# A change to a kernel

A Trainium2 kernel in raw Bass. Each change is traced through the code before it is run; then its result is given, and at the end why.

## The inputs

From the reference program:

~~~python
kernel_name = 'mk_conv_attn_hybrid_d2_conv_nhwc256_8cb289'
~~~

The reference program's inputs, by name, type and shape:

~~~text
x: float32 [8, 32, 32, 256]
L0_conv_conv_w: float32 [3, 3, 256, 192]
L0_conv_conv_b: float32 [192]
L0_conv_qkv_w: float32 [256, 192]
L0_conv_qkv_b: float32 [192]
L0_conv_attn_w: float32 [64, 64]
L0_conv_attn_b: float32 [64]
L0_conv_key_rel_w: float32 [63, 8]
L0_conv_key_rel_h: float32 [63, 8]
L1_attn_W_q: float32 [256, 128]
L1_attn_W_k: float32 [256, 128]
L1_attn_W_v: float32 [256, 128]
L1_attn_W_o: float32 [128, 256]
L1_attn_b_o: float32 [256]
L1_ffn_Wr: float32 [256, 8]
L1_ffn_br: float32 [8]
L1_ffn_W1: float32 [8, 256, 512]
L1_ffn_b1: float32 [8, 512]
L1_ffn_W2: float32 [8, 512, 256]
L1_ffn_b2: float32 [8, 256]
L1_ffn_gamma: float32 [256]
L1_ffn_beta: float32 [256]
~~~

## The kernel

This version passes the check below. Parts that the changes do not touch are left out, as marked.

~~~python
import concourse.bass as bass
from concourse import mybir
from contextlib import ExitStack
f32 = mybir.dt.float32
f32r = mybir.dt.float32r
ALU = mybir.AluOpType
ACT = mybir.ActivationFunctionType
AX = mybir.AxisListType
P = 128
B, H, W, C = 8, 32, 32, 256
TOK = H * W
TT = TOK // P
KC = C // P
NH, DH = 8, 8
DK = NH * DH
CONV_OUT = C - DK
TAPS = 9
HP, WP = H + 2, W + 2
HALF = TOK // 2
GROUPS = 2
HG = NH // GROUPS
REL = 2 * W - 1
GN_SIZE = 8
U = 128
E, F, TOPK = 8, 512, 2
FC = F // P
FIRST = B // 2
def bits(ap):
    return ap.bitcast(f32)
def make_identity(nc, pool, ident, made):
    nc.gpsimd.memset(ident, 0.0)
    pool.drain()
    nc.gpsimd.affine_select(out=ident, in_=ident, compare_op=ALU.not_equal, fill=1.0, base=0,
                            pattern=[[-1, P]], channel_multiplier=1).then_inc(made, 1)
def newton(nc, dve, rstd, var, tmp):
    nc.vector.tensor_tensor(tmp, rstd, rstd, ALU.mult)
    dve.drain()
    nc.vector.tensor_tensor(tmp, tmp, var, ALU.mult)
    dve.drain()
    nc.vector.tensor_scalar(tmp, tmp, -0.5, 1.5, ALU.mult, ALU.add)
# ... lines 41 to 47 stand in the diff
        ident = sb("c_ident", [P, P])
        gavg = sb("c_gavg", [P, P])
        fold = sb("c_fold", [P, DK])
        w_st = bits(hl[:]).rearrange("p a b n -> p (a b n)")[:, 0:KC * TAPS * CONV_OUT].rearrange(
            "p (k t o) -> p k t o", k=KC, t=TAPS)
# ... lines 53 to 71 left out
        st6 = sb("c_st6", [P, KC, 2, 6])
# ... lines 73 to 78 left out
        rstd = sb("c_rstd", [P, KC])
        tmp = sb("c_tmp", [P, KC])
# ... lines 81 to 84 left out
        vT = sb("c_vT", [P, TOK])
        va = sb("c_va", [P, TT, NH, 32])
        acc = [ctx.enter_context(nc.psum_tensor(f"c_acc{i}", [P, HALF], f32)) for i in range(4)]
        wide = [ctx.enter_context(nc.psum_tensor(f"c_wide{i}", [P, TOK], f32)) for i in range(2)]
        w_loaded, w_split, consts = sem("c_w_loaded"), sem("c_w_split"), sem("c_consts")
        w0_high, w0_split = [sem(f"c_w0_high{k}") for k in range(KC)], sem("c_w0_split")
        kr_loaded, rows_loaded, masks = sem("c_kr_loaded"), sem("c_rows_loaded"), sem("c_masks")
        x_loaded, x_turned, xT_ready = sem("c_x_loaded"), sem("c_x_turned"), sem("c_xT_ready")
# ... lines 93 to 102 left out
        UNITS = [("kq", 0), ("conv0", 0), ("kq", 1), ("conv0", 1), ("v", 0), ("conv1", 0), ("v", 1), ("conv1", 1)]
# ... lines 104 to 108 left out
        before = lambda b: FIRST * len(UNITS) + (b - FIRST) * len(UNITS_REL) if later(b) else b * len(UNITS)
# ... lines 110 to 128 left out
        with nc.Block() as block:
# ... lines 130 to 384 left out
            def _(pe):
                def turn(p, first=False):
# ... lines 387 to 437 left out
                def image(b, s, prefetch):
# ... lines 439 to 450 left out
                    for t in range(TT):
                        m = nc.tensor.matmul(wide[1][:, t * DK:(t + 1) * DK], vT[:, t * P:(t + 1) * P], fold[:],
                                             start=True, stop=True)
                    m.then_inc(va_turned, 1)
                for free in unit_read:
                    pe.sem_inc(free, 1)
                pe.sem_inc(va_turned, 1)
                pe.wait_ge(consts, 2)
                turn(0, first=True)
# ... lines 460 to 466 stand in the diff
    ROW_Q = 2 * W + H
    ROW_M = ROW_Q + 3 * DH
    with ExitStack() as ctx:
        sb = lambda name, shape, dt=f32: ctx.enter_context(nc.sbuf_tensor(name, shape, dt))
        sem = lambda name: ctx.enter_context(nc.semaphore(name))
        ident = sb("a_ident", [P, P])
        ones_hot = sb("a_ones_hot", [P, HALF])
        qf = [sb(f"a_qf{i}", [P, HG, 2, TOK], f32r) for i in range(BUFS - 1)]
        qf.append(q_all[:].rearrange("p (h a) n -> p h a n", a=2))
        kf = [sb(f"a_kf{i}", [P, HG, TOK], f32r) for i in range(BUFS - 1)]
# ... lines 477 to 482 left out
        max_loaded = [sem(f"a_max_loaded{h}") for h in range(HG)]
# ... lines 484 to 486 left out
        out_ready, out_stored = sem("a_out_s"), sem("a_out_stored")
# ... lines 488 to 503 left out
        def all_groups(eng, period):
            steps = (NG - 3) // BUFS
# ... lines 506 to 542 left out
        def first_pass_maxima(dve, n, whole, only=None):
# ... lines 544 to 562 left out
        def first_pass(pe, n, j, whole, s, half, va_after=0):
# ... lines 564 to 574 left out
        LAST = B - FIRST
        RELS = [(wh, g) for g in range(GROUPS) for wh in range(2)]
# ... lines 577 to 584 left out
        rel_stored = [sem(f"a_rel_stored{r}") for r in range(len(RELS))]
# ... lines 586 to 589 left out
        with (nc.sbuf_tensor("a_hl", [P, 2, LAST, TOK], f32r) as own_hl, nc.psum_tensor("a_rel0", [P, 4, LAST, W], f32) as r0,
              nc.psum_tensor("a_rel1", [P, 4, LAST, W], f32) as r1, nc.psum_tensor("a_rel2", [P, 4, LAST, W], f32) as r2,
              nc.psum_tensor("a_rel3", [P, 4, LAST, W], f32) as r3, nc.Block() as block):
# ... lines 593 to 595 left out
            def _(sp):
                load_queries(sp, 0, 0)
                sp.wait_ge(built[0], 1)
                load_keys(sp, 0, 0)
                sp.wait_ge(first_stored, 32 * len(RELS))
                load_queries(sp, 1, 1)
                sp.wait_ge(built[1], 1)
                load_keys(sp, 1, 1)
                for r, (wh, g) in enumerate(RELS):
                    sp.wait_ge(rel_lo, RU * (r + 1))
                    for part in range(2):
                        sp.dma_start(rel_d[FIRST:B, g, wh, part].rearrange("b p n -> p b n"), bits(hl[r % 2][:, part])).then_inc(rel_stored[r], 16)
                maxima(sp, 0, 0, True)
                for stored in rel_stored:
                    sp.wait_ge(stored, 32)
            @block.gpsimd
            def _(pool):
                nc.gpsimd.memset(ones_hot[:], 0.0)
                pool.drain()
                xs, ys = [[0, H // 2], [-1, W]], [[-1, H // 2], [0, W]]
                for base, pattern in ((ROW_W[0], xs), (ROW_W[1], xs), (ROW_H[0], ys), (ROW_H[1], ys), (ROW_M, [[0, HALF]])):
                    nc.gpsimd.affine_select(out=ones_hot[:], in_=ones_hot[:], compare_op=ALU.not_equal, fill=1.0, base=-base,
                                            pattern=pattern, channel_multiplier=1)
                    pool.drain()
                nc.gpsimd.sem_inc(made, 1)
                make_identity(nc, pool, ident[:], made)
            @block.scalar
            def _(act):
                for r, (wh, g) in enumerate(RELS):
                    if r == 1:
                        act.wait_ge(made, 1)
                        for h in range(HG):
                            last = nc.scalar.activation(kf[1][:, h].rearrange("p (a n) -> p a n", a=2), both_halves, ACT.Copy)
                        last.then_inc(built[1], 1)
                        act.wait_ge(first_stored, 32 * len(RELS))
                    elif r:
                        act.wait_ge(rel_stored[r - 2], 32)
                    for n in range(RU):
                        act.wait_ge(rel_done, r * RU + n + 1)
                        nc.scalar.activation(rel_target(hl[r % 2][:, 0], wh, n), rel_ps[n % BANKS][:], ACT.Copy).then_inc(rel_hi, 1)
            @block.vector
            def _(dve):
                dve.wait_ge(made, 1)
                for h in range(HG):
                    last = nc.vector.tensor_copy(kf[0][:, h].rearrange("p (a n) -> p a n", a=2), both_halves)
                last.then_inc(built[0], 1)
                for what, i, n in order:
                    if what == "rel":
                        dve.wait_ge(rel_hi, i * RU + n + 1)
                        wh = RELS[i][0]
                        nc.vector.tensor_tensor(rel_target(hl[i % 2][:, 1], wh, n), rel_ps[n % BANKS][:],
                                                rel_target(bits(hl[i % 2][:, 0]), wh, n), ALU.subtract).then_inc(rel_lo, 1)
                    elif what == "logits":
                        logits_max(dve, 0, n, 0, n)
                    else:
                        first_pass_maxima(dve, 0, True, i)
            @block.tensor
            def _(pe):
                for what, i, n in order:
                    if what == "rel":
# ... lines 656 to 658 left out
                        for j in range(4):
                            c = 4 * n + j
                            q = q_all[:, FIRST:B, c::W] if wh == 0 else q_all[:, FIRST:B, c * W:(c + 1) * W]
                            for k, bdp in enumerate((bd_hi, bd_lo)):
                                m = nc.tensor.matmul(rel_ps[n % BANKS][:, j], bdp[:, wh, g, HG * (W - 1 - c):HG * (2 * W - 1 - c)], q,
# ... lines 664 to 667 left out
                        pe.wait_ge(made, 2)
                        pe.wait_ge(loaded[0], 16 * (LOADS - 1))
                    for half in range(2):
                        if what == "logits":
                            logits(pe, 0, 0, n, 0, n, half)
# ... lines 673 to 678 stand in the diff
        st = [ctx.enter_context(nc.psum_tensor(f"a_st{i}", [P, HALF], f32)) for i in range(2)]
        pv = ctx.enter_context(nc.psum_tensor("a_pv", [P, TOK], f32))
        with nc.Block() as block:
            @block.sync
            def _(sp):
# ... lines 684 to 691 left out
                def load_v(n, j):
                    sp.dma_start(va[j][:].rearrange("p t h c -> p (t h c)"), va_d.rearrange("b g p c -> (b g) p c")[n]).then_inc(loaded[j], 16)
# ... lines 694 to 700 left out
                def store(n):
                    sp.wait_ge(out_ready, n * 2 + 4)
                    sp.dma_start(att_d.rearrange("b g p n -> (b g) p n")[n], out[:]).then_inc(out_stored, 16)
                sp.sem_inc(out_stored, 16)
                for n in range(BUFS - 1):
                    load_v(n, n)
                sp.dma_start(bits(kf[BUFS - 1][:]).rearrange("p h (a n) -> p (h a) n", a=2),
                             ones_hot[:].rearrange("p (a n) -> p a n", a=1).to_broadcast([P, 2 * HG, HALF])).then_inc(built[BUFS - 1], 16)
# ... lines 709 to 714 stand in the diff
                    cols = slice(half * HALF, (half + 1) * HALF)
                    act.wait_ge(pv_done, n * 2 * TT + 2 * TT + 3 + half)
                    if half == 0:
                        act.wait_ge(out_stored, n * 16 + 16)
                    nc.scalar.activation(out[:, cols], pv[:, cols], ACT.Copy).then_inc(out_ready, 1)
                def period(n, j, more, ahead):
                    for u in range(NS):
                        t, h, half = u // (2 * HG), u // 2 % HG, u % 2
                        act.wait_ge(st_done, n * NS + u + 1)
                        if h == half == 0:
                            act.wait_ge(pv_done, n * 2 * TT + 2 * t + 2)
                        nc.scalar.activation(probs[:, t % 2, h, half * HALF:(half + 1) * HALF], st[half][:], ACT.Exp
                                             ).then_inc(exp_done, 1)
                        if u in (3, 7) and not (isinstance(n, int) and n == 0):
                            copy_out(n - 1, u // 4)
                all_groups(act, period)
                for half in range(2):
                    copy_out(NG - 1, half)
            @block.vector
            def _(dve):
                def period(n, j, more, ahead):
                    if more:
                        first_pass_maxima(dve, n + 1, ahead)
                all_groups(dve, period)
            @block.tensor
            def _(pe):
# ... lines 741 to 748 left out
                def weighted(n, j, t, half):
# ... lines 750 to 753 left out
                    if t == 0:
                        pe.wait_ge(out_ready, n * 2 + half + 1)
# ... lines 756 to 773 left out
                                for half in range(2):
                                    first_pass(pe, n + 1, (j + 1) % BUFS, ahead, step, half)
                pe.sem_inc(exp_done, 2)
                pe.sem_inc(pv_done, 4)
                pe.sem_inc(out_ready, 2)
# ... lines 779 to 785 stand in the diff
        sem = lambda name: ctx.enter_context(nc.semaphore(name))
        QT = TT // 2
        ident = sb("b_ident", [P, P])
        wp = sb("b_wp", [P, GROUPS, DK])
        pb = sb("b_pb", [P, 1])
        w_st = sb("b_w_st", [P, KC, 3, U])
        w_hi, w_lo = sb("b_w_hi", [P, KC, 3, U], f32r), sb("b_w_lo", [P, KC, 3, U], f32r)
        wo = sb("b_wo", [P, C])
        bo = sb("b_bo", [P, C])
# ... lines 795 to 799 left out
        st6, mv = sb("b_st6", [P, QT, 6]), sb("b_mv", [P, QT, 2])
        var, rstd, tmp, shift = (sb(f"b_{n}", [P, 2, QT]) for n in ("var", "rstd", "tmp", "shift"))
# ... lines 802 to 813 left out
        t_sb = [sb(f"b_t{j}", [P, QT, C]) for j in range(2)]
# ... lines 815 to 821 left out
        consts, proj_loaded, w_loaded, w_split = sem("b_consts"), sem("b_proj_loaded"), sem("b_w_loaded"), sem("b_w_split")
# ... lines 823 to 829 left out
        var_ready, rstd_ready, shift_ready, u_ready, res_ready = (sem(f"b_{n}_s") for n in ("var", "rstd", "shift", "u", "res"))
# ... lines 831 to 876 left out
        half = lambda j: slice(j * HALF, (j + 1) * HALF)
# ... lines 878 to 880 left out
        by_tile = lambda ap: ap.rearrange("p (t c) -> p t c", t=2)
        by_chunk = lambda ap: ap.rearrange("p (c n) -> p c n", c=KC)
        with nc.Block() as block:
# ... lines 884 to 979 left out
            def _(pool):
                nc.gpsimd.memset(wp[:], 0.0).then_inc(consts, 1)
                make_identity(nc, pool, ident[:], consts)
                def run(steps):
                    for what, k, n, s in steps:
                        if what == "proj":
                            pool.wait_ge(att_loaded[k], n * (16 * (1 + GROUPS)) + 16 * (1 + GROUPS))
                            nc.gpsimd.tensor_tensor(att[k][:], att[k][:], rsb[k][:], ALU.mult).then_inc(norm_ready, 1)
                        if what == "apply":
                            x1 = xb[s][:, k * QT:(k + 1) * QT, :]
                            pool.wait_ge(u_ready, n * 2 + k + 1)
                            nc.gpsimd.tensor_tensor(x1, x1, u[:], ALU.add)
                            pool.drain()
                            pool.wait_ge(w_loaded, 16 * 5)
                            nc.gpsimd.tensor_tensor(x1, x1, bo_all, ALU.add).then_inc(res_ready, 1)
                bo_all = bo[:].rearrange("p (a c) -> p a c", a=1).to_broadcast([P, QT, C])
                all_images(pool, run)
# ... lines 997 to 1141 left out
            def _(pe):
                def run(steps):
                    for what, k, n, s in steps:
# ... lines 1145 to 1215 left out
                        elif what == "turn":
                            pe.wait_ge(v_ready, n * 2 + k // 2 + 1)
                            pe.wait_ge(c_read, n * NCS + c_at("turn", k) + 1)
                            for t in range(2):
                                for c in range(KC):
                                    m = nc.tensor.transpose(by_chunk(c_ps[:])[:, c, tile(t)], v2[:, (2 * k + t) % QT, tile(c)], ident[:])
                            m.then_inc(c_done, 1)
                pe.sem_inc(exp_done, 1)
                pe.sem_inc(pT_ready, 1)
                pe.sem_inc(o_read, 1)
                pe.sem_inc(a_read, 1)
                pe.sem_inc(b_read, 1)
                pe.sem_inc(c_read, 1)
# ... lines 1229 to 1235 stand in the diff
        sem = lambda name: ctx.enter_context(nc.semaphore(name))
        parts = sb("r2_parts", [P, B, KC, TT // 2])
        vm = sb("r2_vm", [P, KC, B])
        wr = sb("r2_wr", [P, KC, E])
        br = sb("r2_br", [B, E])
        ones = sb("r2_ones", [B, B])
        lg, rw, scale = sb("r2_lg", [B, E]), sb("r2_rw", [B, E]), sb("r2_scale", [B, E])
        nmax, total = sb("r2_nmax", [B, 1]), sb("r2_total", [B, 1])
        best, idx = sb("r2_best", [B, 8]), sb("r2_idx", [B, 8], mybir.dt.uint32)
        wts = sb("r2_wts", [B, TOPK])
# ... lines 1246 to 1250 left out
        with nc.Block() as block:
            @block.sync
            def _(sp):
                sp.dma_start(parts[:].rearrange("p b c f -> p b (c f)"), vsum_d.rearrange("b p c f -> p b (c f)")).then_inc(loaded, 16)
                sp.dma_start(wr[:], w_r.rearrange("(c p) e -> p c e", p=P)).then_inc(loaded, 16)
                sp.dma_start(br[:], b_r.rearrange("(a e) -> a e", a=1).to_broadcast([B, E])).then_inc(loaded, 16)
                sp.wait_ge(chosen, 1)
                sp.dma_start(wts_d, wts[:]).then_inc(stored, 16)
                sp.dma_start(idx_d, idx[:, 0:TOPK]).then_inc(stored, 16)
                sp.wait_ge(stored, 32)
            @block.scalar
            def _(act):
                for i, (out, in_) in enumerate(((rw, lg), (rw, lg), (wts, best[:, 0:TOPK]))):
                    act.wait_ge(max_ready, i + 1)
                    nc.scalar.activation(out[:], in_ if i == 2 else in_[:], ACT.Exp, bias=nmax[:], accum_out=total[:]
                                         ).then_inc(exp_ready, 1)
            @block.vector
            def _(dve):
# ... lines 1269 to 1295 left out
                softmax(wts[:], best[:, 0:TOPK], 2).then_inc(chosen, 1)
            @block.tensor
            def _(pe):
                pe.wait_ge(vm_ready, 1)
                for c in range(KC):
                    m = nc.tensor.matmul(logits[:], vm[:, c, :], wr[:, c, :], start=c == 0, stop=c == KC - 1)
                m.then_inc(logits_done, 1)
# ... lines 1303 to 1309 stand in the diff
        sem = lambda name: ctx.enter_context(nc.semaphore(name))
# ... lines 1311 to 1326 stand in the diff
        b2w = [sb(f"x_b2w{s}", [P, KC]) for s in range(2)]
        vT = [sb(f"x_vT{s}", [P, KC, TOK]) for s in range(2)]
# ... lines 1329 to 1351 stand in the diff
                steps.append(("hidden", k, b, s))
                if k >= LATE:
                    steps.append(("expert", k - LATE, b, s))
                elif before:
                    steps.append(("expert", UNITS - LATE + k, b - 1, 1 - s))
# ... lines 1357 to 1385 stand in the diff
                out_v = out.rearrange("b h w c -> b (h w) c").rearrange("b (t p) c -> b p t c", p=P)
                t_v = t_d.rearrange("b (t p) c -> b p t c", p=P)
                def load_tokens(n, s, first=False):
                    if not first:
                        sp.wait_ge(z_ready, n * 2)
                        sp.nop(nofuse=True)
                    sp.dma_start(vT[s][:], vT_d[n].rearrange("c p n -> p c n")).then_inc(v_loaded, 16)
                    sp.dma_start(wts[s][:], wts_d[n].rearrange("(a k) -> a k", a=1).to_broadcast([P, TOPK])).then_inc(small_loaded, 16)
                def load_experts(n, s, first=False):
                    sp.dma_start(idx[:], idx_d[n].rearrange("(a k) -> a k", a=1)).then_inc(idx_loaded, 16)
                    if first:
                        load_tokens(n, s, first)
                    sp.wait_ge(idx_loaded, n * 16 + 16)
# ... lines 1399 to 1411 stand in the diff
                        for k, e in enumerate(chosen):
                            sp.dma_start(b1_sb[s][:, k], b1[e].rearrange("(c p) -> p c", p=P)).then_inc(small_loaded, 16)
                            sp.dma_start(b2_sb[s][:, k], b2[e].rearrange("(c p) -> p c", p=P)).then_inc(small_loaded, 16)
                def load_t(n, j, first=False):
                    if not first:
                        sp.wait_ge(out_stored, n * 32 + j * 16)
                        sp.nop(nofuse=True)
                    sp.dma_start(t_sb[:], t_v[n, :, j * HT:(j + 1) * HT, :]).then_inc(t_loaded, 16)
                def store(n, j):
                    sp.wait_ge(out_ready, n * 2 + j + 2)
                    sp.nop(nofuse=True)
                    sp.dma_start(out_v[n, :, j * HT:(j + 1) * HT, :], t_sb[:]).then_inc(out_stored, 16)
# ... lines 1424 to 1432 left out
                load_t(0, 0, first=True)
                sp.dma_start(gam[:], gamma.rearrange("(a c) -> a c", a=1).to_broadcast([P, C])).then_inc(rows_loaded, 16)
                sp.dma_start(bet[:], beta.rearrange("(a c) -> a c", a=1).to_broadcast([P, C])).then_inc(rows_loaded, 16)
                image(0, 0, False, True)
                with sp.Fori(1, B - 2, 2) as b:
                    image(b, 1, True, True)
                    image(b + 1, 0, True, True)
                image(B - 1, 1, True, False)
                store(B - 1, 1)
# ... lines 1442 to 1463 stand in the diff
            def _(act):
                def run(steps):
                    for what, k, n, s in steps:
                        if what == "split":
# ... lines 1468 to 1540 stand in the diff
                def run(steps):
                    for what, k, n, s in steps:
# ... lines 1543 to 1588 stand in the diff
def build(nc, a, out):
    def scratch(name, shape, dt=f32):
        return nc.dram_tensor(name, shape, dt, kind="Internal").ap()
    mixT_d = scratch("mixT_d", (B, KC, P, TOK))
    kq_d = scratch("kq_d", (B, GROUPS, 2, 2, HG * DH, TOK))
    rel_d = scratch("rel_d", (B, GROUPS, 2, 2, P, TOK))
    va_d = scratch("va_d", (B, GROUPS, P, TT * HG * 32))
    att_d = scratch("att_d", (B, GROUPS, P, TOK))
    rsum_d = scratch("rsum_d", (B, GROUPS, HG, TOK))
    t_d = scratch("t_d", (B, TOK, C))
    vT_d = scratch("vT_d", (B, KC, P, TOK))
    vsum_d = scratch("vsum_d", (B, P, KC, TT // 2))
    wts_d, idx_d = scratch("wts_d", (B, TOPK)), scratch("idx_d", (B, TOPK), mybir.dt.uint32)
    with (nc.sbuf_tensor("shared", [P, 2, FIRST, TOK], f32r) as shared,
          nc.sbuf_tensor("q_all", [P, B, TOK], f32r) as q_all,
          nc.sbuf_tensor("bd_hi", [P, 2, GROUPS, REL * HG], f32r) as bd_hi,
          nc.sbuf_tensor("bd_lo", [P, 2, GROUPS, REL * HG], f32r) as bd_lo,
          nc.semaphore("rel_first_stored") as first_stored):
# ... lines 1607 to 1627 left out
~~~

## The check

Each version is built for the chip and then run in the instruction-level simulator with its race detector on. The run must end, and the outputs must be finite and agree with the reference within bounds. A version can fail by a data race, a semaphore race, a deadlock, NaN or inf, wrong values, a read of memory that it has not written, or a refusal by the build. The simulator fills memory that was never written with NaN and refuses most reads of bytes that still belong to an earlier tile. The race detector takes semaphore waits and drains, with what follows from them, as order. Queue order serves between TensorE's matmuls and transposes, except in the row-tile case below; on another engine it does not order a compute instruction's write after an earlier compute instruction's read, whatever the distance. It also counts as data races, when nothing orders them, two engines on one PSUM bank and 32-partition quadrant, reads included; two matmuls from different row tiles of one tiling mode into one bank and quadrant; and two Pool instructions in which different Q7 cores both read or both write the same 16 partitions, the cores being counted from each operand's start partition. A wait on an engine's compute instruction covers its earlier compute instructions. Most reads of SBUF or PSUM bytes last written under another tensor's name are refused, padding included.

## Change 1, to the kernel above

~~~diff
--- before.py
+++ after.py
@@ -41,7 +41,7 @@
     dve.drain()
     nc.vector.tensor_tensor(rstd, rstd, tmp, ALU.mult)
     dve.drain()
-def conv_phase(nc, x, conv_w, conv_b, qkv_w, qkv_b, rel_w, rel_h, q_all, bd_hi, bd_lo, hl, rel_stored, mixT_d, kq_d, rel_d, va_d):
+def convolutions(nc, x, conv_w, conv_b, qkv_w, qkv_b, rel_w, rel_h, q_all, bd_hi, bd_lo, hl, rel_stored, mixT_d, kq_d, rel_d, va_d):
     with ExitStack() as ctx:
         sb = lambda name, shape, dt=f32: ctx.enter_context(nc.sbuf_tensor(name, shape, dt))
         sem = lambda name: ctx.enter_context(nc.semaphore(name))
@@ -460,7 +460,7 @@
                 group_mean(0)
                 group_dev(0)
                 all_images(pe, image)
-def attention_phase(nc, q_all, bd_hi, bd_lo, shared, first_stored, kq_d, rel_d, va_d, att_d):
+def attention(nc, q_all, bd_hi, bd_lo, shared, first_stored, kq_d, rel_d, va_d, att_d, w1, w2, w_d):
     NG = B * GROUPS
     BUFS = 3
     ROW_W, ROW_H = (0, W), (2 * W, 2 * W + H // 2)
@@ -673,6 +673,9 @@
                         else:
                             first_pass(pe, 0, 0, True, i, half, va_after=16)
         kf.append(sb(f"a_kf{BUFS - 1}", [P, HG, TOK], f32r))
+        w_st = sb("a_w_st", [P, F])
+        w_hi, w_lo = bd_hi[:].rearrange("p w g n -> p (w g n)")[:, 0:F], bd_lo[:].rearrange("p w g n -> p (w g n)")[:, 0:F]
+        w_loaded, w_split, w_stored = sem("a_w_loaded"), sem("a_w_split"), sem("a_w_stored")
         va = [sb(f"a_va{i}", [P, TT, HG, 32]) for i in range(BUFS)]
         probs = bits(shared[:])
         out = sb("a_out", [P, TOK])
@@ -709,6 +712,29 @@
                 all_groups(sp, period)
                 store(NG - 1)
                 sp.wait_ge(out_stored, 16 * (NG + 1))
+            @block.gpsimd
+            def _(pool):
+                w1_v = w1.rearrange("e (c p) f -> e c p f", p=P)
+                w2_v = w2.rearrange("e (h c p) d -> e h p c d", h=2, p=P)
+                for e in range(E):
+                    for i in range(4):
+                        n = 4 * e + i
+                        if n:
+                            pool.wait_ge(w_split, n)
+                        if i < 2:
+                            pool.dma_start(w_st[:], w1_v[e, i]).then_inc(w_loaded, 16)
+                        else:
+                            pool.dma_start(w_st[:].rearrange("p (c d) -> p c d", c=2), w2_v[e, i - 2]).then_inc(w_loaded, 16)
+                        pool.wait_ge(w_loaded, 16 * (n + 1))
+                        if n:
+                            pool.wait_ge(w_stored, 32 * n)
+                        nc.gpsimd.tensor_copy(w_hi, w_st[:])
+                        pool.drain()
+                        nc.gpsimd.tensor_tensor(w_lo, w_st[:], bits(w_hi), ALU.subtract).then_inc(w_split, 1)
+                        pool.wait_ge(w_split, n + 1)
+                        for part, buf in enumerate((w_hi, w_lo)):
+                            pool.dma_start(w_d[e, :, i, part], bits(buf)).then_inc(w_stored, 16)
+                pool.wait_ge(w_stored, 32 * 4 * E)
             @block.scalar
             def _(act):
                 def copy_out(n, half):
@@ -779,7 +805,7 @@
                 all_groups(pe, period)
                 for half in range(2):
                     weighted(NG - 1, (NG - 1) % BUFS, TT - 1, half)
-def self_attention_phase(nc, x, attn_w, attn_b, w_q, w_k, w_v, w_o, b_o, mixT_d, att_d, rsum_d, t_d, vT_d, vsum_d):
+def self_attention(nc, x, attn_w, attn_b, w_q, w_k, w_v, w_o, b_o, mixT_d, att_d, rsum_d, t_d, vT_d, vsum_d):
     with ExitStack() as ctx:
         sb = lambda name, shape, dt=f32: ctx.enter_context(nc.sbuf_tensor(name, shape, dt))
         ps = lambda name, n: ctx.enter_context(nc.psum_tensor(name, [P, n], f32))
@@ -1229,7 +1255,7 @@
                 pe.wait_ge(consts, 2)
                 pe.wait_ge(proj_loaded, 16 * (NH + 1))
                 all_images(pe, run)
-def router_phase(nc, w_r, b_r, vsum_d, wts_d, idx_d):
+def router(nc, w_r, b_r, vsum_d, wts_d, idx_d):
     CAPACITY = float(-(-B * TOK * 5 // (4 * E)))
     with ExitStack() as ctx:
         sb = lambda name, shape, dt=f32: ctx.enter_context(nc.sbuf_tensor(name, shape, dt))
@@ -1303,7 +1329,7 @@
                 pe.wait_ge(made, 1)
                 pe.wait_ge(rw_ready, 1)
                 nc.tensor.matmul(loads[:], ones[:], rw[:], start=True, stop=True).then_inc(loads_done, 1)
-def expert_phase(nc, w1, b1, w2, b2, gamma, beta, t_d, vT_d, wts_d, idx_d, out):
+def experts(nc, b1, b2, gamma, beta, t_d, vT_d, wts_d, idx_d, w_d, out):
     with ExitStack() as ctx:
         sb = lambda name, shape, dt=f32: ctx.enter_context(nc.sbuf_tensor(name, shape, dt))
         ps = lambda name, n: ctx.enter_context(nc.psum_tensor(name, [P, n], f32))
@@ -1311,16 +1337,13 @@
         HT = TT // 2
         UNITS = 2 * TOPK * FC
         LATE = 3
-        NW = 2 * TOPK
         HB = 4
+        GB = 3
         ident = sb("x_ident", [P, P])
         gam, bet = sb("x_gam", [P, C]), sb("x_bet", [P, C])
+        power = sb("x_power", [P, HT])
         idx = sb("x_idx", [1, TOPK], mybir.dt.uint32)
-        w1_st, w2_st = sb("x_w1_st", [P, TOPK, KC, F]), sb("x_w2_st", [P, TOPK, FC, C])
-        w1_hi = [sb(f"x_w1_hi{s}", [P, TOPK, KC, F], f32r) for s in range(2)]
-        w1_lo = [sb(f"x_w1_lo{s}", [P, TOPK, KC, F], f32r) for s in range(2)]
-        w2_hi = [sb(f"x_w2_hi{s}", [P, TOPK, FC, C], f32r) for s in range(2)]
-        w2_lo = [sb(f"x_w2_lo{s}", [P, TOPK, FC, C], f32r) for s in range(2)]
+        w = [sb(f"x_w{s}", [P, TOPK, 4, 2, F], f32r) for s in range(2)]
         b1_sb = [sb(f"x_b1{s}", [P, TOPK, FC]) for s in range(2)]
         b2_sb = [sb(f"x_b2{s}", [P, TOPK, KC]) for s in range(2)]
         wts = [sb(f"x_wts{s}", [P, TOPK]) for s in range(2)]
@@ -1329,23 +1352,24 @@
         v_hi = [sb(f"x_v_hi{s}", [P, KC, TOK], f32r) for s in range(2)]
         v_lo = [sb(f"x_v_lo{s}", [P, KC, TOK], f32r) for s in range(2)]
         t_sb = sb("x_t", [P, HT, C])
-        hid = [sb(f"x_hid{i}", [P, HALF]) for i in range(2)]
+        hid = [sb(f"x_hid{i}", [P, HALF]) for i in range(GB)]
         h_hi = [sb(f"x_h_hi{i}", [P, HALF], f32r) for i in range(HB)]
         h_lo = [sb(f"x_h_lo{i}", [P, HALF], f32r) for i in range(HB)]
         z = sb("x_z", [P, KC, HALF])
         zt = sb("x_zt", [P, HT, C])
         st6, mv = sb("x_st6", [P, HT, 6]), sb("x_mv", [P, HT, 2])
-        var, rstd, tmp = sb("x_var", [P, HT]), sb("x_rstd", [P, HT]), sb("x_tmp", [P, HT])
+        var, rstd, shift = sb("x_var", [P, HT]), sb("x_rstd", [P, HT]), sb("x_shift", [P, HT])
         h_ps = [ps(f"x_h_ps{i}", HALF) for i in range(2)]
         y_ps = [[ps(f"x_y_ps{j}{c}", HALF) for c in range(KC)] for j in range(2)]
         z_ps = [ps(f"x_z_ps{i}", 2 * C) for i in range(2)]
         consts, idx_loaded, small_loaded, v_loaded = (sem(f"x_{n}") for n in ("consts", "idx_l", "small_l", "v_l"))
-        w_loaded = [sem(f"x_w_loaded{i}") for i in range(NW)]
+        w_loaded = [sem(f"x_w_loaded{i}") for i in range(2 * TOPK)]
         rows_loaded, t_loaded = sem("x_rows_l"), sem("x_t_l")
-        whi_ready, w_split, vhi_ready, v_split = sem("x_whi_s"), sem("x_w_split"), sem("x_vhi_s"), sem("x_v_split")
-        h_done, hid_ready, h_split, y_done = sem("x_h_done"), sem("x_hid_s"), sem("x_h_split"), sem("x_y_done")
-        z_ready, turned, zt_ready = sem("x_z_s"), sem("x_turned"), sem("x_zt_s")
-        var_ready, rstd_ready, normed_ready, out_ready, out_stored = (sem(f"x_{n}") for n in ("var_s", "rstd_s", "normed_s", "out_s", "out_stored"))
+        vhi_ready, v_split = sem("x_vhi_s"), sem("x_v_split")
+        h_done, hid_ready, hhi_ready, h_split, y_done = (sem(f"x_{n}") for n in ("h_done", "hid_s", "hhi_s", "h_split", "y_done"))
+        z_ready, turned, power_ready = sem("x_z_s"), sem("x_turned"), sem("x_power_s")
+        var_ready, rstd_ready, shift_ready, normed_ready, out_ready, out_stored = (
+            sem(f"x_{n}") for n in ("var_s", "rstd_s", "shift_s", "normed_s", "out_s", "out_stored"))
         def period(b, s, before, after):
             steps = []
             for k in range(UNITS):
@@ -1357,29 +1381,26 @@
                 j = k // (UNITS // 2)
                 if before or j:
                     n, q = (b, s) if j else (b - 1, 1 - s)
-                    what = {LATE - 1: "sum", LATE + 1: "turn", LATE + 2: "stats", LATE + 3: "rsqrt", LATE + 4: "norm"}.get(k % (UNITS // 2))
+                    what = {LATE - 1: "sum", LATE: "turn", LATE + 1: "stats", LATE + 2: "shift", LATE + 3: "norm", LATE + 4: "final"}.get(k % (UNITS // 2))
                     if what:
                         steps.append((what, 1 - j, n, q))
-                if k == UNITS - 4 and after:
-                    steps.append(("split", 0, b + 1, 1 - s))
-                if 0 <= k - UNITS // 2 < NW and after:
-                    steps.append(("weights", k - UNITS // 2, b + 1, 1 - s))
+                if k >= UNITS - 4 and k < UNITS - 4 + KC and after:
+                    steps.append(("split", k - UNITS + 4, b + 1, 1 - s))
             return steps
         def all_images(eng, run):
-            run([("split", 0, 0, 0)] + [("weights", i, 0, 0) for i in range(NW)])
+            run([("split", c, 0, 0) for c in range(KC)])
             run(period(0, 0, False, True))
             with eng.Fori(1, B - 1, 2) as b:
                 run(period(b, 1, True, True))
                 run(period(b + 1, 0, True, True))
             run(period(B - 1, 1, True, False))
             run([("expert", UNITS - LATE + k, B - 1, 1) for k in range(LATE)])
-            run([(what, 1, B - 1, 1) for what in ("sum", "turn", "stats", "rsqrt", "norm")])
+            run([(what, 1, B - 1, 1) for what in ("sum", "turn", "stats", "shift", "norm", "final")])
         half = lambda j: slice(j * HALF, (j + 1) * HALF)
         tile = lambda t: slice(t * P, (t + 1) * P)
-        def weight(i, s):
-            k, second = i // 2, i % 2
-            return [w[:, k] for w in ((w2_st, w2_hi[s], w2_lo[s]) if second else (w1_st, w1_hi[s], w1_lo[s]))]
         unit = lambda k: (k // (UNITS // 2), k // FC % TOPK, k % FC)
+        by_tile = lambda i: z_ps[i // 2][:, i % 2 * C:(i % 2 + 1) * C]
+        SMALL = 16 * (2 * TOPK + 1)
         with nc.Block() as block:
             @block.sync
             def _(sp):
@@ -1399,13 +1420,14 @@
                     sp.nop(nofuse=True)
                     chosen = [sp.value_load(idx[0:1, k:k + 1], min_val=0, max_val=E - 1) for k in range(TOPK)]
                     if not first:
-                        sp.wait_ge(w_split, n * NW)
+                        sp.wait_ge(y_done, n * UNITS - UNITS + HB)
                         sp.nop(nofuse=True)
                     for k, e in enumerate(chosen):
-                        sp.dma_start(w1_st[:, k], w1[e].rearrange("(c p) f -> p c f", p=P)).then_inc(w_loaded[2 * k], 16)
-                        sp.dma_start(w2_st[:, k], w2[e].rearrange("(c p) d -> p c d", p=P)).then_inc(w_loaded[2 * k + 1], 16)
+                        for second in range(2):
+                            sp.dma_start(bits(w[s][:, k, 2 * second:2 * second + 2]), w_d[e, :, 2 * second:2 * second + 2]
+                                         ).then_inc(w_loaded[2 * k + second], 16)
                     if not first:
-                        sp.wait_ge(small_loaded, n * (16 * (2 * TOPK + 1)))
+                        sp.wait_ge(small_loaded, n * SMALL)
                         sp.nop(nofuse=True)
                         load_tokens(n, s)
                     with nc.allow_non_contiguous_dma(reason="biases of an expert, a word per partition"):
@@ -1442,22 +1464,12 @@
                 sp.wait_ge(out_stored, 32 * B)
             @block.gpsimd
             def _(pool):
-                wide = lambda row: row[:].rearrange("p (a c) -> p a c", a=1).to_broadcast([P, HT, C])
                 def run(steps):
                     for what, k, n, s in steps:
-                        if what == "weights":
-                            pool.wait_ge(whi_ready, n * NW + k + 1)
-                            st, hi, lo = weight(k, s)
-                            nc.gpsimd.tensor_tensor(lo, st, bits(hi), ALU.subtract).then_inc(w_split, 1)
-                        if what == "norm":
-                            pool.wait_ge(rows_loaded, 32)
-                            pool.wait_ge(normed_ready, n * 2 + k + 1)
-                            nc.gpsimd.tensor_tensor(zt[:], zt[:], wide(gam), ALU.mult)
-                            pool.drain()
-                            nc.gpsimd.tensor_tensor(zt[:], zt[:], wide(bet), ALU.add)
-                            pool.drain()
-                            pool.wait_ge(t_loaded, n * 32 + k * 16 + 16)
-                            nc.gpsimd.tensor_tensor(t_sb[:], t_sb[:], zt[:], ALU.add).then_inc(out_ready, 1)
+                        if what == "shift":
+                            pool.wait_ge(var_ready, n * 2 + k + 1)
+                            nc.gpsimd.tensor_tensor(rstd[:], var[:], power[:], ALU.pow).then_inc(rstd_ready, 1)
+                nc.gpsimd.memset(power[:], -0.5)
                 make_identity(nc, pool, ident[:], consts)
                 all_images(pool, run)
             @block.scalar
@@ -1468,73 +1480,71 @@
                             act.wait_ge(v_loaded, n * 16 + 16)
                             if not (isinstance(n, int) and n == 0):
                                 act.wait_ge(y_done, n * UNITS - UNITS + HB)
-                            nc.scalar.activation(v_hi[s][:], vT[s][:], ACT.Copy).then_inc(vhi_ready, 1)
-                        if what == "weights":
-                            act.wait_ge(w_loaded[k], n * 16 + 16)
-                            st, hi, lo = weight(k, s)
-                            nc.scalar.activation(hi, st, ACT.Copy).then_inc(whi_ready, 1)
+                            nc.scalar.activation(v_hi[s][:, k], vT[s][:, k], ACT.Copy).then_inc(vhi_ready, 1)
                         if what == "hidden":
                             j, e, f = unit(k)
                             act.wait_ge(h_done, n * UNITS + k + 1)
                             act.wait_ge(h_split, n * UNITS + k + 1)
                             if k == 0:
-                                act.wait_ge(small_loaded, n * (16 * (2 * TOPK + 1)) + 16 * (2 * TOPK + 1))
-                            nc.scalar.activation(hid[k % 2][:], h_ps[k % 2][:], ACT.Gelu, bias=b1_sb[s][:, e, f:f + 1]
+                                act.wait_ge(small_loaded, n * SMALL + SMALL)
+                            nc.scalar.activation(hid[k % GB][:], h_ps[k % 2][:], ACT.Gelu, bias=b1_sb[s][:, e, f:f + 1]
                                                  ).then_inc(hid_ready, 1)
-                        if what == "turn":
-                            for i in range(2):
-                                act.wait_ge(turned, n * 4 + k * 2 + i + 1)
-                                if i == 0:
-                                    act.wait_ge(out_ready, n * 2 + k + 1)
-                                nc.scalar.activation(zt[:, 2 * i:2 * i + 2, :], z_ps[i][:].rearrange("p (t c) -> p t c", t=2),
-                                                     ACT.Copy).then_inc(zt_ready, 1)
-                        if what == "rsqrt":
-                            nc.scalar.preload_act_table_set("natural_log_exp_and_others")
-                            act.wait_ge(var_ready, n * 2 + k + 1)
-                            nc.scalar.activation(rstd[:], var[:], ACT.Ln)
+                            act.wait_ge(y_done, n * UNITS + k + 1)
                             act.drain()
-                            nc.scalar.activation(rstd[:], rstd[:], ACT.Exp, scale=-0.5).then_inc(rstd_ready, 1)
+                            nc.scalar.activation(h_hi[k % HB][:], hid[k % GB][:], ACT.Copy, scale=wts[s][:, e:e + 1]).then_inc(hhi_ready, 1)
+                        if what == "norm":
+                            act.wait_ge(shift_ready, n * 2 + k + 1)
+                            act.wait_ge(out_ready, n * 2 + k + 1)
+                            for i in range(HT):
+                                last = nc.scalar.activation(zt[:, i, :], by_tile(i), ACT.Identity, bias=shift[:, i:i + 1], scale=rstd[:, i:i + 1])
+                            last.then_inc(normed_ready, 1)
                 all_images(act, run)
             @block.vector
             def _(dve):
+                row = lambda r: r[:].rearrange("p (a c) -> p a c", a=1).to_broadcast([P, HT, C])
                 def run(steps):
                     for what, k, n, s in steps:
                         if what == "split":
-                            dve.wait_ge(vhi_ready, n + 1)
-                            nc.vector.tensor_tensor(v_lo[s][:], vT[s][:], bits(v_hi[s][:]), ALU.subtract).then_inc(v_split, 1)
-                            dve.wait_ge(small_loaded, n * (16 * (2 * TOPK + 1)) + 16 * (2 * TOPK + 1))
-                            nc.vector.tensor_scalar(b2w[s][:], b2_sb[s][:, 0], wts[s][:, 0:1], None, ALU.mult)
-                            dve.drain()
-                            nc.vector.scalar_tensor_tensor(b2w[s][:], b2_sb[s][:, 1], wts[s][:, 1:2], b2w[s][:], ALU.mult, ALU.add)
+                            dve.wait_ge(vhi_ready, n * KC + k + 1)
+                            nc.vector.tensor_tensor(v_lo[s][:, k], vT[s][:, k], bits(v_hi[s][:, k]), ALU.subtract).then_inc(v_split, 1)
+                            if k == 0:
+                                dve.wait_ge(small_loaded, n * SMALL + SMALL)
+                                nc.vector.tensor_scalar(b2w[s][:], b2_sb[s][:, 0], wts[s][:, 0:1], None, ALU.mult)
+                                dve.drain()
+                                nc.vector.scalar_tensor_tensor(b2w[s][:], b2_sb[s][:, 1], wts[s][:, 1:2], b2w[s][:], ALU.mult, ALU.add)
                         if what == "hidden":
                             j, e, f = unit(k)
-                            dve.wait_ge(hid_ready, n * UNITS + k + 3)
-                            dve.wait_ge(y_done, n * UNITS + k + 1)
-                            nc.vector.tensor_scalar(h_hi[k % HB][:], hid[k % 2][:], wts[s][:, e:e + 1], None, ALU.mult)
-                            dve.drain()
-                            nc.vector.scalar_tensor_tensor(h_lo[k % HB][:], hid[k % 2][:], wts[s][:, e:e + 1], bits(h_hi[k % HB][:]),
+                            dve.wait_ge(hhi_ready, n * UNITS + k + 1)
+                            nc.vector.scalar_tensor_tensor(h_lo[k % HB][:], hid[k % GB][:], wts[s][:, e:e + 1], bits(h_hi[k % HB][:]),
                                                            ALU.mult, ALU.subtract).then_inc(h_split, 1)
                         if what == "sum":
                             dve.wait_ge(y_done, n * UNITS + (k + 1) * (UNITS // 2) + HB)
+                            dve.wait_ge(turned, n * 2 + k)
                             for c in range(KC):
                                 last = nc.vector.scalar_tensor_tensor(z[:, c, :], y_ps[k][c][:], b2w[s][:, c:c + 1], vT[s][:, c, half(k)],
                                                                       ALU.add, ALU.add)
                             last.then_inc(z_ready, 1)
                         if what == "stats":
-                            dve.wait_ge(zt_ready, n * 4 + k * 2 + 4)
+                            dve.wait_ge(turned, n * 2 + k + 1)
                             for i in range(HT):
-                                nc.vector.bn_stats(st6[:, i, :], zt[:, i, :])
+                                nc.vector.bn_stats(st6[:, i, :], by_tile(i))
                             dve.drain()
                             for i in range(HT):
                                 nc.vector.bn_aggr(mv[:, i, :], st6[:, i, :])
                             dve.drain()
                             nc.vector.tensor_scalar(var[:], mv[:, :, 1], 1e-5, None, ALU.add).then_inc(var_ready, 1)
+                        if what == "shift":
+                            dve.wait_ge(rstd_ready, n * 2 + k + 1)
+                            nc.vector.scalar_tensor_tensor(shift[:], mv[:, :, 0], -1.0, rstd[:], ALU.mult, ALU.mult).then_inc(shift_ready, 1)
                         if what == "norm":
-                            dve.wait_ge(rstd_ready, n * 2 + k + 1)
-                            newton(nc, dve, rstd[:], var[:], tmp[:])
-                            for i in range(HT):
-                                last = nc.vector.tensor_scalar(zt[:, i, :], zt[:, i, :], mv[:, i, 0:1], rstd[:, i:i + 1], ALU.subtract, ALU.mult)
-                            last.then_inc(normed_ready, 1)
+                            dve.wait_ge(rows_loaded, 32)
+                            dve.wait_ge(t_loaded, n * 32 + k * 16 + 16)
+                            nc.vector.tensor_tensor(t_sb[:], t_sb[:], row(bet), ALU.add)
+                        if what == "final":
+                            dve.wait_ge(normed_ready, n * 2 + k + 1)
+                            nc.vector.tensor_tensor(zt[:], zt[:], row(gam), ALU.mult)
+                            dve.drain()
+                            nc.vector.tensor_tensor(t_sb[:], t_sb[:], zt[:], ALU.add).then_inc(out_ready, 1)
                 all_images(dve, run)
             @block.tensor
             def _(pe):
@@ -1543,46 +1553,68 @@
                         if what == "hidden":
                             j, e, f = unit(k)
                             if k == 0:
-                                pe.wait_ge(v_split, n + 1)
+                                pe.wait_ge(v_split, n * KC + KC)
                             if j == f == 0:
-                                pe.wait_ge(w_split, n * NW + 2 * e + 1)
+                                pe.wait_ge(w_loaded[2 * e], n * 16 + 16)
                             pe.wait_ge(hid_ready, n * UNITS + k + 1)
                             i = 0
                             for c in range(KC):
-                                for w, v in ((w1_hi, v_hi), (w1_hi, v_lo), (w1_lo, v_hi)):
-                                    m = nc.tensor.matmul(h_ps[k % 2][:], w[s][:, e, c, tile(f)], v[s][:, c, half(j)],
+                                for part, v in ((0, v_hi), (0, v_lo), (1, v_hi)):
+                                    m = nc.tensor.matmul(h_ps[k % 2][:], w[s][:, e, c, part, tile(f)], v[s][:, c, half(j)],
                                                          start=i == 0, stop=i == 3 * KC - 1)
                                     i += 1
                             m.then_inc(h_done, 1)
                         if what == "expert":
                             j, e, f = unit(k)
-                            pe.wait_ge(h_split, n * UNITS + k + 3)
+                            pe.wait_ge(h_split, n * UNITS + k + 4)
                             if j == f == 0:
-                                pe.wait_ge(w_split, n * NW + 2 * e + 2)
+                                pe.wait_ge(w_loaded[2 * e + 1], n * 16 + 16)
                             if k % (UNITS // 2) == 0:
                                 pe.wait_ge(z_ready, n * 2 + j + 1)
                             first, last = e + f == 0, e == TOPK - 1 and f == FC - 1
                             for c in range(KC):
-                                for i, (w, h) in enumerate(((w2_hi, h_hi), (w2_hi, h_lo), (w2_lo, h_hi))):
-                                    m = nc.tensor.matmul(y_ps[j][c][:], w[s][:, e, f, tile(c)], h[k % HB][:],
-                                                         start=first and i == 0, stop=last and i == 2)
+                                for i, (part, h) in enumerate(((0, h_hi), (0, h_lo), (1, h_hi))):
+                                    m = nc.tensor.matmul(y_ps[j][c][:], w[s][:, e, 2 + f // 2, part, f % 2 * C + c * P:f % 2 * C + (c + 1) * P],
+                                                         h[k % HB][:], start=first and i == 0, stop=last and i == 2)
                             m.then_inc(y_done, 1)
                         if what == "turn":
                             pe.wait_ge(z_ready, n * 2 + k + 3)
-                            for i in range(2):
-                                pe.wait_ge(zt_ready, n * 4 + k * 2 + i + 1)
-                                for t in range(2):
-                                    for c in range(KC):
-                                        m = nc.tensor.transpose(z_ps[i][:, t * C + c * P:t * C + (c + 1) * P], z[:, c, tile(2 * i + t)], ident[:])
-                                m.then_inc(turned, 1)
+                            pe.wait_ge(normed_ready, n * 2 + k)
+                            for i in range(HT):
+                                for c in range(KC):
+                                    m = nc.tensor.transpose(by_tile(i)[:, tile(c)], z[:, c, tile(i)], ident[:])
+                            m.then_inc(turned, 1)
                 pe.sem_inc(hid_ready, 2)
-                pe.sem_inc(h_split, 2)
+                pe.sem_inc(h_split, GB)
                 pe.sem_inc(y_done, HB)
                 pe.sem_inc(z_ready, 2)
-                pe.sem_inc(zt_ready, 2)
                 pe.sem_inc(out_ready, 1)
                 pe.wait_ge(consts, 1)
                 all_images(pe, run)
+_operands = {}
+def conv_phase(nc, *operands):
+    _operands["conv"] = operands
+def attention_phase(nc, *operands):
+    _operands["attention"] = operands
+def self_attention_phase(nc, *operands):
+    _operands["self_attention"] = operands
+def router_phase(nc, *operands):
+    _operands["router"] = operands
+def expert_phase(nc, w1, b1, w2, b2, gamma, beta, t_d, vT_d, wts_d, idx_d, out):
+    x, conv_w, conv_b, qkv_w, qkv_b, rel_w, rel_h = _operands["conv"][:7]
+    mixT_d, kq_d, rel_d, va_d = _operands["conv"][12:]
+    att_d = _operands["attention"][8]
+    w_d = nc.dram_tensor("w_d", (E, P, 4, 2, F), f32, kind="Internal").ap()
+    with (nc.sbuf_tensor("p_shared", [P, 2, FIRST, TOK], f32r) as shared,
+          nc.sbuf_tensor("p_q_all", [P, B, TOK], f32r) as q_all,
+          nc.sbuf_tensor("p_bd_hi", [P, 2, GROUPS, REL * HG], f32r) as bd_hi,
+          nc.sbuf_tensor("p_bd_lo", [P, 2, GROUPS, REL * HG], f32r) as bd_lo,
+          nc.semaphore("p_first_stored") as first_stored):
+        convolutions(nc, x, conv_w, conv_b, qkv_w, qkv_b, rel_w, rel_h, q_all, bd_hi, bd_lo, shared, first_stored, mixT_d, kq_d, rel_d, va_d)
+        attention(nc, q_all, bd_hi, bd_lo, shared, first_stored, kq_d, rel_d, va_d, att_d, w1, w2, w_d)
+    self_attention(nc, *_operands["self_attention"])
+    router(nc, *_operands["router"])
+    experts(nc, b1, b2, gamma, beta, t_d, vT_d, wts_d, idx_d, w_d, out)
 _INS = ["x"] + ["L0_conv_" + n for n in ("conv_w", "conv_b", "qkv_w", "qkv_b", "attn_w", "attn_b", "key_rel_w", "key_rel_h")] + \
     ["L1_attn_" + n for n in ("W_q", "W_k", "W_v", "W_o", "b_o")] + \
     ["L1_ffn_" + n for n in ("Wr", "br", "W1", "b1", "W2", "b2", "gamma", "beta")]
~~~

### Trace

1. Hunks in order.
   - The phase functions are renamed. `attention` gains `w1, w2, w_d`.
   - Attention gains `a_w_st` [128,512], views of `bd_hi`/`bd_lo` as `w_hi`/`w_lo`, three semaphores and a Pool block that fills `w_d`.
   - `experts` loses its weight staging and the split semaphores. It gets `x_w0/1` [P,2,4,2,512], `power`, `shift`, a third `hid` and `hhi_ready`.
   - The schedule becomes sum 2, turn 3, stats 4, shift 5, norm 6, final 7. Splits go per chunk at k=12,13.
   - The sync queue now waits `y_done` before loading weights from `w_d`, four DMAs on `w_loaded[0..3]`.
   - Pool computes `pow`. ACT writes `h_hi` and the normalised tile. DVE does `h_lo`, statistics, beta and gamma. PE waits `w_loaded` directly.
   - Wrappers store operands, and `expert_phase` runs everything.

2. Operands. `_operands["conv"][12:]` skips seven inputs and `q_all, bd_hi, bd_lo, hl, rel_stored`, leaving `mixT_d, kq_d, rel_d, va_d`. In attention, `att_d` is index 8. Both fit the signatures. The call sites in `build` are left out.

3. Space in attention. In bytes per partition: `q_all` 32768, shared 32768, bd 2·4032=8064, `qf` 65536, three `kf` 49152, `ones_hot` 2048, `ident` 512, `va` 12288, `out` 4096. The sum is 207232, and `a_w_st` makes it 209280 against about 212,800. The rest of the allocations are left out, so the total cannot be formed. The experts' weights shrink to 65536, and that phase is far below the limit. Its PSUM is 2+4+2=8 banks.

4. Pool block, n=0. Load `w_st`, wait 16, copy, `drain`, subtract, wait `w_split` 1, then two stores. At n=1, `wait_ge(w_split, 1)` protects `w_st` and `wait_ge(w_stored, 32)` protects `w_hi`/`w_lo`. At n=31 the waits are 512 and 992, and the last is 1024=32·4·8. Each wait takes the full count of every DMA issued so far, so no partial mix is possible. Printed PE reads of `bd_hi` lie in the preceding Block. This closes.

5. Layout. Rows 0,1 hold w1 chunks c; rows 2,3 hold w2 with `(h c p)`, so f = 2h+c. PE reads `2 + f // 2` and `f % 2 * C + c * P`; for f=3 that is row 3, columns 256 on. Correct. `w_d[e, :, 2:4]` matches `w[s][:, k, 2:4]` as [P,2,2,512].

6. Hidden path. ACT gelu k waits `h_split` 16n+k+1 with 3 preset, so unit k-3 has left `hid[k%3]`. ACT's own earlier read of that slot precedes an `act.drain()`. `h_hi[k%4]` waits `y_done` 16n+k+1 with 4 preset, so expert k-4 is done. DVE waits `hhi_ready` 16n+k+1. PE expert k waits `h_split` 16n+k+4 = 3+16n+k+1. Expert k-4 is issued at step k-1, so no cycle arises. Closed.

7. Normalisation. Turn waits `z_ready` 2n+k+3 and `normed_ready` 2n+k, so the old `z_ps` readers are finished. Stats waits `turned` 2n+k+1, ACT reads only after `shift_ready`, and DVE's `z_ps` reads precede that increment, so no bank is shared at once. Could Pool overwrite `rstd` while ACT still reads it? Pool's `var_ready` follows stats, which follows `turned`, which follows the previous `normed_ready`. Ordered. `zt` is guarded by `out_ready` 2n+k+1 with 1 preset. `t_sb` plus beta is separated from the last add by `dve.drain()`. `power` is set before the `drain` in `make_identity`. The bias is -mean·rstd, so the values are right. Whether Pool accepts `ALU.pow` the Trainium skill does not say.

8. Reuse of `w[s]`. Loading image n waits `y_done` 16n-12. With 4 preset this is 16(n-1) experts, so image n-2 is finished, and `w[s]` is free. The data buffer is safe. Are the semaphores? The old wait `w_split, n * NW` also proved that image n-1's four loads had been consumed. The new one proves that only for image n-2.

9. Take n=2, loaded during period 1. The sync queue's wait is `y_done` 20, met by expert 15 of image 0, which PE issues at k=2 of period 1. PE's waits for image 1 are:
   - `w_loaded[0]` ≥ 32 at hidden 0, k=0, before that expert;
   - `w_loaded[1]` ≥ 32 at expert 0, k=3, after it;
   - `w_loaded[2]` ≥ 32 at hidden 4, k=4, after it;
   - `w_loaded[3]` ≥ 32 at expert 4, k=7, after it.

   So by this wait image 2's DMAs may increment `w_loaded[1..3]` while PE's wait for 32 is open. If image 1's DMAs are still in flight then, either set of sixteen increments can contribute. The Trainium skill's DMA page says two DMAs in flight on one semaphore can meet a wait before the first has landed, and that completion is not FIFO per issuing engine.

10. Does something else order them? `wait_ge(small_loaded, n * SMALL)` comes after the weight DMAs and counts other transfers. `z_ready` is likewise waited later, in `load_tokens`. The body of `image` is left out, so `load_experts` might stand after `store(b - 1, 1)`. That store needs the final of period b at k=7. The final needs ACT norm at k=6, behind ACT hidden 6 and so PE hidden 6, which covers PE's waits on `w_loaded[1]` and `[2]`. DVE hidden 7 precedes the final and needs ACT's `y_done` 16b+8, that is 4 preset plus experts 0 to 3. Expert 4, which holds the wait on `w_loaded[3]`, is not covered.

11. Could `load_experts` stand later still, after `store(b, 0)`? That store needs the final at k=15, while ACT's split at k=12 waits `v_loaded` for b+1, which `load_experts` supplies. It would hang, so it cannot stand there. In every workable place among the printed waits, `w_loaded[3]` for b+1 is unordered with PE's wait for b. An unseen wait in `image` is one escape.

12. Remaining: v split waits `n*KC+KC`, `b2w` writes lie after drains, and the tail runs all six steps for image 7. These are sound.

13. The forecast is a semaphore race on `w_loaded[3]` (and possibly `[1]` and `[2]`): image n's weight DMAs are issued before PE is known to have passed its wait for image n-1. If image n-1's DMAs can still be in flight then, the same lack of order would undermine the data reads, but the ambiguous wait is met first. The uncertainty is the unprinted body of `image` and how strictly the detector treats same-queue DMAs.

Verdict before the run: it fails with a semaphore race (chance of passing: 42 in 100).

### Result

The version failed with a data race.

~~~text
RaceCondition: Single-core race (core 0)
WRITE(x_hid0) without proper synchronization with prior op READ(x_hid0) which is DVE instruction #1690, but this WRITE is only synchronized with DVE instructions through #1687.
Prior Instruction I-14049 : DVE TensorScalarPtr wait:S[x_hhi_s]>=16 out=[dt.float32r@x_h_lo3_set:[[512, 128], [1, 512]]] in=[dt.float32@x_hid0_set:[[512, 128], [1, 512]], dt.float32@x_wts0_set+1:[[2, 128], [1, 1]], dt.float32@x_h_hi3_set:[[512, 128], [1, 512]]] op0=AluOpType.mult reverse0=False op1=AluOpType.subtract reverse1=False apply_transpose=False is_tensor_scalar_addr=False is_scalar_tensor_tensor=True is_tensor_tensor_scan=False negate_second_output=False  update:S[x_h_split]++1
Current Instruction I-13539 : ACT Activation wait:S[x_small_l]>=R[Activation_tmp_13536] out=[dt.float32@x_hid0_set:[[512, 128], [1, 512]]] in=[dt.float32@x_h_ps0_set:[[512, 128], [1, 512]], dt.float32@x_b11_set:[[8, 128], [1, 1]], 1, 0] func=ActivationFunctionType.Gelu  update:S[x_hid_s]++1
~~~

## Trying a fix

The message says ACT's Gelu writes `x_hid0` (bias `x_b11`: image 1) before DVE instruction #1690 is known to have read it. That read waits `x_hhi_s` >= 16 and writes `x_h_lo3`: unit 15 of image 0. The fault is `hid[k % GB]`: 16 units are no multiple of 3, so units 15 and 0 both take slot 0. At n=1, k=0 `act.wait_ge(h_split, n * UNITS + k + 1)` asks 17; less the preset 3, that proves units 0 to 13 only. Step 6 missed the wrap. A repair can ask `n * UNITS + GB` at unit 0; a fourth buffer would change more counts. The neighbouring suspicion is steps 9 and 10's: by the new wait `w_loaded[3]` is unordered with PE's wait for the image before, so in this repair the sync queue also waits for the previous load's counts.

~~~diff
--- before.py
+++ after.py
@@ -1421,4 +1421,6 @@
                     chosen = [sp.value_load(idx[0:1, k:k + 1], min_val=0, max_val=E - 1) for k in range(TOPK)]
                     if not first:
+                        for loaded in w_loaded:
+                            sp.wait_ge(loaded, n * 16)
                         sp.wait_ge(y_done, n * UNITS - UNITS + HB)
                         sp.nop(nofuse=True)
@@ -1485,5 +1487,5 @@
                             j, e, f = unit(k)
                             act.wait_ge(h_done, n * UNITS + k + 1)
-                            act.wait_ge(h_split, n * UNITS + k + 1)
+                            act.wait_ge(h_split, n * UNITS + max(k + 1, GB))
                             if k == 0:
                                 act.wait_ge(small_loaded, n * SMALL + SMALL)
~~~

At image 1 the wait becomes 19, so unit 15's DVE read, and ACT's own read before it, are finished. Units 1 and 2 inherit this, and image 0 is met by the preset 3. Unit 15 needs nothing from the next period, so no cycle arises. The four new waits count loads already issued, which orders the later increments after those PE counts. The remaining risk is a fault later than image 1, or in the unprinted `image`. Chance of passing: 77 in 100.

The patched version passed the check.

The pass confirms that asking `n * UNITS + GB` at unit 0 closes the race on `hid`. The patched version was not run on a chip. The patch cures the fault and keeps three slots; the Gelu of unit 0 now comes after DVE's `h_lo` of units 14 and 15 of the image before, and the sync queue now waits for the previous weight loads to land before it issues the next ones. The `w_loaded` waits were not tested alone, so the pass does not prove that they were needed.

## Why change 1 failed

A guard that counts back exactly as many units as there are slots fits a restarting slot index only if the slot count divides the units per image. The rule comes from the code's arithmetic. Before the change two slots divided 16. A chip could be harmed: the Trainium skill's architecture overview says engines synchronise only through semaphores, and `h_lo` could be formed from another unit's activations.

The trace in hindsight. Step 6 went wrong: "so unit k-3 has left `hid[k%3]`". It assumed a ring that runs on across images and tried no k = 0 of a later image. The printed `hid[k % GB]`, `UNITS = 2 * TOPK * FC` and `GB = 3` were enough to find it.

Its next sentence, that ACT's own read precedes an `act.drain()`, fails at the same trip: unit 15's Copy comes after unit 15's drain, and no drain stands before the Gelu of unit 0. The patched wait covers that read too, through DVE's wait on `hhi_ready`.

Steps 8 to 11 counted the `w_loaded` waits correctly, but step 13 ranked that suspicion first because step 6 had missed a fault that is met earlier. Whether it would fail alone was not run. In the patched version the sync queue waits for the earlier loads' full counts before it issues the next ones, so the later increments follow those that PE's wait counted.

To carry over. When a buffer count changes and the slot index restarts each iteration, check whether the count divides the units per iteration, and run the guard by hand at unit 0 of the second iteration. Where it does not divide, the guard must still cover the last use of the slot in the iteration before, as the patched wait does.
